# Attention value layout split by batch, per-batch output matmuls into one PSUM bank, and earlier release of the input buffer and one context bank

A Trainium2 kernel in raw Bass, reviewed for correctness before it was run.

## The reference

~~~python
import numpy as np
import jax
import jax.numpy as jnp
def _softmax(x, axis=-1):
    return jax.nn.softmax(x, axis=axis)
def _gelu(x):
    return jax.nn.gelu(x, approximate=True)
def _silu(x):
    return jax.nn.silu(x)
def _sigmoid(x):
    return jax.nn.sigmoid(x)
def _layernorm(x, axis=-1, eps=1e-05):
    m = jnp.mean(x, axis=axis, keepdims=True)
    v = jnp.var(x, axis=axis, keepdims=True)
    return (x - m) / jnp.sqrt(v + eps)
def _scatter_add(tgt, idx, src, axis=0):
    return tgt.at[idx].add(src)
def _segment_sum(src, seg, n):
    return jax.ops.segment_sum(src, seg, n)
kernel_name = 'mk_decoder_postln_d1_seqx_r8_c645d6'
def setup_inputs(seed: int=0):
    np.random.seed(seed)
    _w = jnp.asarray
    def _rec_inputs():
        import jax
        import jax.numpy as jnp
        _rk = jax.random.key(seed)
        x = 7.22e-05 + 1 * jax.random.normal(jax.random.fold_in(_rk, 1), (32, 64, 256), jnp.float32)
        _lenS = 64 - jax.random.randint(jax.random.fold_in(_rk, 7), (32,), 0, max(1, 64 // 4) + 1, jnp.int32)
        _lenS2 = 64 - jax.random.randint(jax.random.fold_in(_rk, 8), (32,), 0, max(1, 64 // 4) + 1, jnp.int32)
        _ctx_512P = jax.random.normal(jax.random.fold_in(_rk, 11), (32, 16, 64), jnp.float32)
        _ctx_512c = jax.random.dirichlet(jax.random.fold_in(_rk, 511), 0.3 * jnp.ones((16,), jnp.float32), (32, 64))
        _ctx_512t = jnp.einsum('bsk,bkd->bsd', _ctx_512c, _ctx_512P)
        _ctx_512t = _ctx_512t * jax.lax.rsqrt(jnp.mean(jnp.square(_ctx_512t)) + 1e-12) * 0.953939
        ctx_512 = -0.000514642 + 1.00011 * (_ctx_512t + 0.3 * jax.random.normal(jax.random.fold_in(_rk, 611), (32, 64, 64), jnp.float32))
        return (x, ctx_512)
    x, ctx_512 = _rec_inputs()
    def _L0_attn_setup():
        import jax, jax.numpy as jnp
        import numpy as np
        HIDDEN = 256
        NUM_HEADS = 16
        HEAD_DIM = HIDDEN // NUM_HEADS
        QB = 127.0
        EPS = 1e-05
        ROPE_BASE = 10000.0
        def _ste(x, xq):
            return x + jax.lax.stop_gradient(xq - x)
        def bitlinear(x, w):
            s = jnp.mean(jnp.abs(w)) + EPS
            wq = jnp.clip(jnp.round(w / s), -1.0, 1.0) * s
            wq = _ste(w, wq)
            g = jnp.max(jnp.abs(x), axis=-1, keepdims=True) + EPS
            xq = jnp.clip(jnp.round(x * (QB / g)), -QB, QB) * (g / QB)
            xq = _ste(x, xq)
            return jnp.einsum('...i,oi->...o', xq, wq)
        def _rotate_half(x):
            x1, x2 = jnp.split(x, 2, axis=-1)
            return jnp.concatenate([-x2, x1], axis=-1)
        def apply_rope(q, k):
            S, D = (q.shape[-2], q.shape[-1])
            inv_freq = 1.0 / ROPE_BASE ** (jnp.arange(0, D, 2, dtype=jnp.float32) / D)
            t = jnp.arange(S, dtype=jnp.float32)
            freqs = jnp.outer(t, inv_freq)
            emb = jnp.concatenate([freqs, freqs], axis=-1)
            cos, sin = (jnp.cos(emb), jnp.sin(emb))
            q = q * cos + _rotate_half(q) * sin
            k = k * cos + _rotate_half(k) * sin
            return (q, k)
        key = jax.random.key(seed)
        k0, k1, k2, k3, k4 = jax.random.split(key, 5)
        B, S = (2, 256)
        hidden_states = jax.random.normal(k0, (B, S, HIDDEN), dtype=jnp.float32)
        init_scale = 0.02
        w_q = jax.random.normal(k1, (HIDDEN, HIDDEN), dtype=jnp.float32) * init_scale
        w_k = jax.random.normal(k2, (HIDDEN, HIDDEN), dtype=jnp.float32) * init_scale
        w_v = jax.random.normal(k3, (HIDDEN, HIDDEN), dtype=jnp.float32) * init_scale
        w_o = jax.random.normal(k4, (HIDDEN, HIDDEN), dtype=jnp.float32) * init_scale
        return {'hidden_states': hidden_states, 'w_q': w_q, 'w_k': w_k, 'w_v': w_v, 'w_o': w_o}
    _L0_attn_all = _L0_attn_setup()
    _L0_attn_in = {k: v for k, v in _L0_attn_all.items() if k in ('w_q', 'w_k', 'w_v', 'w_o')}
    del _L0_attn_all
    def _L0_xattn_setup():
        import jax, jax.numpy as jnp
        import numpy as np
        B, S, E = (2, 256, 256)
        QH, KVH = (32, 8)
        D = E // QH
        G = QH // KVH
        DROPOUT = 1.0
        key = jax.random.key(seed)
        k1, k2, k3 = jax.random.split(key, 3)
        q = jax.random.normal(k1, (B, S, E), dtype=jnp.float32)
        k = jax.random.normal(k2, (B, S, E // G), dtype=jnp.float32)
        v = jax.random.normal(k3, (B, S, E // G), dtype=jnp.float32)
        return {'q': q, 'k': k, 'v': v}
    _L0_xattn_all = _L0_xattn_setup()
    _L0_xattn_in = {k: v for k, v in _L0_xattn_all.items() if k in ()}
    del _L0_xattn_all
    def _L0_ffn_setup():
        import jax, jax.numpy as jnp
        import numpy as np
        TOP_K = 2
        NUM_EXPERTS = 8
        ROUTE_SCALE = 1.0
        key = jax.random.key(seed)
        ks = jax.random.split(key, 8)
        bs, slen, dim, hidden, E = (4, 128, 256, 128, NUM_EXPERTS)
        s = 0.02
        return {'x': jax.random.normal(ks[0], (bs, slen, dim), jnp.float32), 'gate_w': jax.random.normal(ks[1], (E, dim), jnp.float32) * s, 'w1': jax.random.normal(ks[2], (E, hidden, dim), jnp.float32) * s, 'w2': jax.random.normal(ks[3], (E, dim, hidden), jnp.float32) * s, 'w3': jax.random.normal(ks[4], (E, hidden, dim), jnp.float32) * s, 'ws1': jax.random.normal(ks[5], (hidden, dim), jnp.float32) * s, 'ws2': jax.random.normal(ks[6], (dim, hidden), jnp.float32) * s, 'ws3': jax.random.normal(ks[7], (hidden, dim), jnp.float32) * s}
    _L0_ffn_all = _L0_ffn_setup()
    _L0_ffn_in = {k: v for k, v in _L0_ffn_all.items() if k in ('gate_w', 'w1', 'w2', 'w3', 'ws1', 'ws2', 'ws3')}
    del _L0_ffn_all
    return {'x': x, 'ctx_512': ctx_512, 'L0_attn_w_q': _L0_attn_in['w_q'], 'L0_attn_w_k': _L0_attn_in['w_k'], 'L0_attn_w_v': _L0_attn_in['w_v'], 'L0_attn_w_o': _L0_attn_in['w_o'], 'L0_ffn_gate_w': _L0_ffn_in['gate_w'], 'L0_ffn_w1': _L0_ffn_in['w1'], 'L0_ffn_w2': _L0_ffn_in['w2'], 'L0_ffn_w3': _L0_ffn_in['w3'], 'L0_ffn_ws1': _L0_ffn_in['ws1'], 'L0_ffn_ws2': _L0_ffn_in['ws2'], 'L0_ffn_ws3': _L0_ffn_in['ws3']}
def reference(x, ctx_512, L0_attn_w_q, L0_attn_w_k, L0_attn_w_v, L0_attn_w_o, L0_ffn_gate_w, L0_ffn_w1, L0_ffn_w2, L0_ffn_w3, L0_ffn_ws1, L0_ffn_ws2, L0_ffn_ws3):
    import jax
    import jax.numpy as jnp
    def _L0_attn_ref(hidden_states, w_q, w_k, w_v, w_o):
        import jax, jax.numpy as jnp
        import numpy as np
        HIDDEN = 256
        NUM_HEADS = 16
        HEAD_DIM = HIDDEN // NUM_HEADS
        QB = 127.0
        EPS = 1e-05
        ROPE_BASE = 10000.0
        def _ste(x, xq):
            return x + jax.lax.stop_gradient(xq - x)
        def bitlinear(x, w):
            s = jnp.mean(jnp.abs(w)) + EPS
            wq = jnp.clip(jnp.round(w / s), -1.0, 1.0) * s
            wq = _ste(w, wq)
            g = jnp.max(jnp.abs(x), axis=-1, keepdims=True) + EPS
            xq = jnp.clip(jnp.round(x * (QB / g)), -QB, QB) * (g / QB)
            xq = _ste(x, xq)
            return jnp.einsum('...i,oi->...o', xq, wq)
        def _rotate_half(x):
            x1, x2 = jnp.split(x, 2, axis=-1)
            return jnp.concatenate([-x2, x1], axis=-1)
        def apply_rope(q, k):
            S, D = (q.shape[-2], q.shape[-1])
            inv_freq = 1.0 / ROPE_BASE ** (jnp.arange(0, D, 2, dtype=jnp.float32) / D)
            t = jnp.arange(S, dtype=jnp.float32)
            freqs = jnp.outer(t, inv_freq)
            emb = jnp.concatenate([freqs, freqs], axis=-1)
            cos, sin = (jnp.cos(emb), jnp.sin(emb))
            q = q * cos + _rotate_half(q) * sin
            k = k * cos + _rotate_half(k) * sin
            return (q, k)
        B, S, H = hidden_states.shape
        scale = 1.0 / np.sqrt(HEAD_DIM)
        def split_heads(x):
            return x.reshape(B, S, NUM_HEADS, HEAD_DIM).transpose(0, 2, 1, 3)
        q = split_heads(bitlinear(hidden_states, w_q))
        k = split_heads(bitlinear(hidden_states, w_k))
        v = split_heads(bitlinear(hidden_states, w_v))
        q, k = apply_rope(q, k)
        attn_scores = jnp.einsum('bhqd,bhkd->bhqk', q, k) * scale
        attn_weights = jax.nn.softmax(attn_scores, axis=-1)
        ctx = jnp.einsum('bhqk,bhkd->bhqd', attn_weights, v)
        ctx = ctx.transpose(0, 2, 1, 3).reshape(B, S, H)
        return bitlinear(ctx, w_o)
    def _L0_xattn_ref(q, k, v):
        import jax, jax.numpy as jnp
        import numpy as np
        B, S, E = (2, 256, 256)
        QH, KVH = (32, 8)
        D = E // QH
        G = QH // KVH
        DROPOUT = 1.0
        b, s, _ = q.shape
        qh = q.reshape(b, s, KVH, G, D).transpose(0, 2, 3, 1, 4)
        kh = k.reshape(b, s, KVH, D).transpose(0, 2, 1, 3)
        vh = v.reshape(b, s, KVH, D).transpose(0, 2, 1, 3)
        scale = 1.0 / jnp.sqrt(jnp.float32(D))
        scores = jnp.einsum('bkgsd,bktd->bkgst', qh, kh) * scale
        attn = jax.nn.softmax(scores, axis=-1) / DROPOUT
        out = jnp.einsum('bkgst,bktd->bkgsd', attn, vh)
        return out.transpose(0, 3, 1, 2, 4).reshape(b, s, E)
    def _L0_ffn_ref(x, gate_w, w1, w2, w3, ws1, ws2, ws3):
        import jax, jax.numpy as jnp
        import numpy as np
        TOP_K = 2
        NUM_EXPERTS = 8
        ROUTE_SCALE = 1.0
        bs, slen, dim = x.shape
        xf = x.reshape(-1, dim)
        logits = (xf @ gate_w.T).astype(jnp.float32)
        scores = jax.nn.sigmoid(logits)
        top_scores, sel_idx = jax.lax.top_k(scores, TOP_K)
        top_scores = top_scores * ROUTE_SCALE
        routed = jnp.zeros_like(xf)
        for k in range(TOP_K):
            xs = xf * top_scores[:, k][:, None]
            h1 = jnp.einsum('td,ehd->teh', xs, w1)
            h3 = jnp.einsum('td,ehd->teh', xs, w3)
            h = jax.nn.silu(h1) * h3
            onehot = jax.nn.one_hot(sel_idx[:, k], NUM_EXPERTS, dtype=h.dtype)
            routed = routed + jnp.einsum('teh,te,edh->td', h, onehot, w2)
        shared = jax.nn.silu(xf @ ws1.T) * (xf @ ws3.T) @ ws2.T
        out = (shared + routed).reshape(bs, slen, dim)
        return out
    x = _layernorm(x + _L0_attn_ref(x, L0_attn_w_q, L0_attn_w_k, L0_attn_w_v, L0_attn_w_o), axis=-1)
    x = _layernorm(x + _L0_xattn_ref(x, ctx_512, ctx_512), axis=-1)
    x = _layernorm(x + _L0_ffn_ref(x, L0_ffn_gate_w, L0_ffn_w1, L0_ffn_w2, L0_ffn_w3, L0_ffn_ws1, L0_ffn_ws2, L0_ffn_ws3), axis=-1)
    return x
_drawn_inputs = setup_inputs
def setup_inputs(seed=0):
    import zlib
    import numpy as np
    out = dict(_drawn_inputs(seed))
    spreads = {}
    factors = {'L0_attn_w_q': 8.0,
     'L0_attn_w_k': 8.0,
     'L0_attn_w_v': 8.0,
     'L0_attn_w_o': 8.0,
     'L0_ffn_gate_w': 8.0,
     'L0_ffn_w1': 8.0,
     'L0_ffn_w2': 8.0,
     'L0_ffn_w3': 8.0,
     'L0_ffn_ws1': 4.839,
     'L0_ffn_ws2': 4.749,
     'L0_ffn_ws3': 4.768}
    for name, (base, spread) in spreads.items():
        noise = np.random.default_rng([zlib.crc32(name.encode()), seed]).standard_normal(out[name].shape)
        drawn = base * np.exp(spread * noise) if base else spread * noise
        out[name] = jnp.asarray(drawn.astype(out[name].dtype))
    for name, factor in factors.items():
        out[name] = (out[name] * factor).astype(out[name].dtype)
    return out
~~~

## The kernel before

This version passed the check below.

Parts that the change does not touch are left out, as marked.

~~~python
from contextlib import ExitStack
import concourse.bass as bass
import numpy as np
from concourse import mybir
F32 = mybir.dt.float32
F32R = mybir.dt.float32r
F16 = mybir.dt.float16
BF16 = mybir.dt.bfloat16
ALU = mybir.AluOpType
ACT = mybir.ActivationFunctionType
AX = mybir.AxisListType
RMAX = bass.bass_isa.ReduceOp.max
RADD = bass.bass_isa.ReduceOp.add
P = 128
SEQ = 64
HID = 256
KC = HID // P
NE = 8
NB = 5
SH = 16
SD = HID // SH
SP_ = SH // 2
XP = 16
XD = 8
EPS = 1e-5
QB = 127.0
MAGIC = 12582912.0
TINY = 1e-30
WA = 2 * 2 * SD + 2
WB = 2 * 2 * XD + 2
C_IDENT = 0
C_SELA = C_IDENT + P
C_SELB = C_SELA + SP_ * P
C_DUP = C_SELB + XP * P
C_COS = C_DUP + P
C_SIN = C_COS + SD
C_MASKA = C_SIN + SD
C_HALF = C_MASKA + 2
C_RANK = C_HALF + 2
C_END = C_RANK + NE
def constants():
    c = np.zeros((P, C_END), np.float32)
    c[:, C_IDENT:C_IDENT + P] = np.eye(P)
    col = np.arange(P)
    for pair in range(SP_):
        for part in range(2):
            c[part * SH + 2 * pair + col // SEQ, C_SELA + pair * P + col] = -1.0
    for pair in range(XP):
        for part in range(2):
            c[part * 2 * XP + 2 * pair + col // SEQ, C_SELB + pair * P + col] = -1.0
    for b in range(2):
        c[b * SEQ + col % SEQ, C_DUP + col] = 1.0
# ... lines 53 to 65 left out
def decoder_layer(nc, x, x_perm, ctx_in, wq, wk, wv, wo, gate, w1, w2, w3, ws1, ws2, ws3, const, out):
    ntiles = x.shape[0]
    with ExitStack() as stack:
        def sb(name, shape, dt=F32):
            return stack.enter_context(nc.sbuf_tensor(name, shape, dt))
        def bank(name):
            return stack.enter_context(nc.psum_tensor(name, [P, 512], F32))
        def sem(name):
            return stack.enter_context(nc.semaphore(name))
# ... lines 75 to 104 left out
        COLS = (2 * NE + 2) * P + NE
# ... lines 106 to 114 left out
        xres = sb("xres", [P, HID])
        ga = sb("ga", [P, 12])
        gall = sb("gall", [P, 1])
        gv = sb("gv", [P, 2])
        rnd = sb("rnd", [P, HID])
        xq = sb("xq", [P, HID], BF16)
        xqT = sb("xqT", [P, KC, P], BF16)
        rope_c = sb("rope_c", [P, 2 * HID])
        rope_s = sb("rope_s", [P, 2 * HID])
        rope = sb("rope", [P, 2 * HID])
        qk_parts = sb("qk_parts", [P, 2 * SP_, 4, 32], F16)
        gvd = sb("gvd", [P, 2])
        vA = sb("vA", [P, SP_, WA])
        qs = sb("qs", [P, SP_, P], F16)
        ks = sb("ks", [P, SP_, 2, 2, SEQ], F16)
        mA = sb("mA", [P, SH])
        mpA = sb("mpA", [P, P], BF16)
        mTA = sb("mTA", [P, P], BF16)
        probsA = sb("probsA", [P, SP_, P])
        rsA = sb("rsA", [P, SH])
        att = sb("att", [P, HID])
        rnd2 = sb("rnd2", [P, HID])
        xq2 = sb("xq2", [P, HID], BF16)
        xq2T = sb("xq2T", [P, KC, P], BF16)
        resA = sb("resA", [P, HID])
        stA = sb("stA", [P, 12])
        x1 = sb("x1", [P, HID])
        ctxt = sb("ctxt", [P, SEQ])
        ctxd = sb("ctxd", [P, 2, SEQ])
        gb = sb("gb", [P, 8])
        call = sb("call", [P, 1])
        cnorm = sb("cnorm", [P, SEQ])
        c_parts = sb("c_parts", [P, 8 * (P + XD)], F16)
        x_parts = sb("x_parts", [P, 8, 4, 32], F16)
        vB = sb("vB", [P, 4, WB])
        xs = sb("xs", [P, 8, P], F16)
        cs = sb("cs", [P, 2, 2, 4, SEQ], F16)
        mB = sb("mB", [P, 2 * XP])
        mpB = sb("mpB", [P, P], BF16)
        mTB = sb("mTB", [P, P], BF16)
        probsB = sb("probsB", [P, XP, P])
        rsB = sb("rsB", [P, 2 * XP])
        attB = sb("attB", [P, HID])
        resB = sb("resB", [P, HID])
        stB = sb("stB", [P, 12])
        x2 = sb("x2", [P, HID])
        xTh = sb("xTh", [P, KC, P], F32R)
# ... lines 162 to 173 left out
        PA = [bank("PA0"), bank("PA1")]
        PB = [bank("PB0"), bank("PB1")]
        UP = [bank("UP0"), bank("UP1")]
        TR = bank("TR")
        ACC = bank("ACC")
# ... lines 179 to 234 left out
        def each(ap, n, d):
            return ap.rearrange("p (n o) -> p n o", o=1).broadcast_to([P, n, d])
        def heads(ap, d):
            return ap.rearrange("p (h d) -> p h d", d=d)
        LEFT_HI, LEFT_LO = slice(0, 3, 2), slice(1, 4, 2)
        RIGHT_HI, RIGHT_LO = slice(0, 4, 3), slice(1, 3)
# ... lines 241 to 253 left out
        def rows(dram, t):
            if isinstance(t.base, int):
                n = t.base + t.shift
                return dram[n:n + 1].rearrange("a p c -> (a p) c")
            return dram[bass.ds(t.base + t.shift, 1)].rearrange("a p c -> (a p) c")
        block = stack.enter_context(nc.Block())
        @block.sync
        def _(sp):
            sp.dma_start(cst[:], const).then_inc(ld_cst, 16)
            for n, w in enumerate((wq, wk, wv, wo)):
                sp.dma_start(watt[:, n], w).then_inc(ld_att[n], 16)
            def load_x(t):
                if t.later:
                    sp.wait_ge(xq_ready, at(t, xq_ready, 0))
                sp.dma_start(xin[:], rows(x, t)).then_inc(xin_ld, 16)
            def load_residual(t):
                if t.later:
                    sp.wait_ge(resA_ready, at(t, resA_ready, 0))
                sp.dma_start(xres[:], rows(x_perm, t)).then_inc(xres_ld, 16)
            def load_context(t):
                if t.later:
                    sp.wait_ge(c_ready, at(t, c_ready, 0))
                sp.dma_start(ctxt[:], rows(ctx_in, t)).then_inc(ctxt_ld, 16)
            def load_context_v(t):
                if t.later:
                    sp.wait_ge(vB_ready, at(t, vB_ready, 0))
                for half in range(2):
                    sp.dma_start(ctxd[half * SEQ:(half + 1) * SEQ],
                                 rows(ctx_in, t).rearrange("(b k) d -> k b d", b=2)).then_inc(ctxd_ld, 16)
            def store(t):
                sp.wait_ge(y_ready, at(t, y_ready, 1))
                sp.dma_start(rows(out, t), y[:]).then_inc(y_out, 16)
            load_x(Tile(0))
            load_residual(Tile(0))
            load_context(Tile(0))
            load_context_v(Tile(0))
            for kc in range(KC):
                view = w13[:, kc, 0:NE * 2 * P].rearrange("p (b m n) -> p b m n", b=NE // 2, m=2)
                for m, w in enumerate((w1, w3)):
                    sp.dma_start(view[:, :, m], w[kc].rearrange("p (b n) -> p b n", b=NE // 2)).then_inc(ld_ffn, 16)
                for m, w in enumerate((ws1, ws3)):
                    first = (2 * NE + m) * P
                    sp.dma_start(w13[:, kc, first:first + P], w[kc]).then_inc(ld_ffn, 16)
            sp.dma_start(w13[:, :, (2 * NE + 2) * P:], gate).then_inc(ld_ffn, 16)
            sp.dma_start(w2f[:, 0:NE], w2).then_inc(ld_ffn, 16)
            sp.dma_start(w2f[:, NE], ws2).then_inc(ld_ffn, 16)
            load_x(Tile(1))
            load_x(Tile(2))
# ... lines 302 to 317 left out
            for n in (3, 2, 1):
                store(Tile(ntiles - n))
            sp.wait_ge(y_out, 16 * ntiles)
        FFN_LOADS = 16 * (4 * KC + 3)
        @block.vector
        def _(dve):
            V = nc.vector
            V.memset(neghalf[:], -0.5)
            V.memset(negone[:], -1.0)
            V.memset(mpA[:], 0.0)
            V.memset(mpB[:], 0.0)
            V.memset(vA[:], 0.0)
            V.memset(c_parts[:], 0.0)
            V.memset(vB[:], 0.0).then_inc(set_up, 1)
            dve.wait_ge(set_up, 1)
            for v, w in ((vA, WA), (vB, WB)):
                V.memset(v[0:SEQ, :, w - 2:w - 1], 1.0)
                last = V.memset(v[SEQ:P, :, w - 1:w], 1.0)
            last.then_inc(set_up, 1)
            for k in range(4):
                dve.wait_ge(ld_att[k], 16)
                V.tensor_reduce(wabs[:, k:k + 1], watt[:, k].rearrange("p k n -> p (k n)"), axis=AX.X, op=ALU.add,
                                apply_absolute_value=True).then_inc(wabs_ready, 1)
            dve.wait_ge(wsum_ready, 1)
            links = 0
            def wlink(ins):
                nonlocal links
                links += 1
                ins.then_inc(wchain, 1)
                dve.wait_ge(wchain, links)
            wlink(V.tensor_scalar(wscale[:], wsum[:], 1.0 / (HID * HID), EPS, ALU.mult, ALU.add))
            wlink(V.reciprocal(winv[:], wscale[:]))
            dest = (wqk[:, :, 0:HID], wqk[:, :, HID:2 * HID], wv_t[:], wo_t[:])
            def ternary(k):
# ... lines 352 to 356 left out
            ternary(1)
            src = wqk[:].rearrange("p k (h two d) -> p (k h) two d", two=2, d=SD // 2)
            rot = wqk_rot[:].rearrange("p k (h two d) -> p (k h) two d", two=2, d=SD // 2)
            V.tensor_copy(rot[:, :, 0], src[:, :, 1])
            V.tensor_copy(rot[:, :, 1], src[:, :, 0])
            wlink(V.tensor_tensor(score_c[:], wscale[:, 0:1], wscale[:, 1:2], ALU.mult))
            wlink(V.tensor_scalar(score_c[:], score_c[:], 1.0 / (QB * QB * SD ** 0.5), None, ALU.mult))
            wlink(V.tensor_scalar(v_c[:], wscale[:, 2:3], 1.0 / QB, None, ALU.mult))
            V.tensor_scalar(o_c[:], wscale[:, 3:4], 1.0 / QB, None, ALU.mult).then_inc(watt_ready, 1)
            def ternary_v_o():
                ternary(2)
                ternary(3)
                dve.sem_inc(watt_ready, 1)
            def low_parts_w13(kc):
                dve.wait_ge(ffn_hi, kc + 1)
                V.tensor_tensor(w13l[:, kc], w13[:, kc], w13h[:, kc].bitcast(F32), ALU.subtract).then_inc(ffn_lo, 1)
            def inverse_sums(banks, w, rs, n):
                for k in range(2):
                    last = V.reciprocal(rs[:, k * 2 * n:(k + 1) * 2 * n].rearrange("p (q h) -> p q h", h=2),
                                        heads(banks[k][:, 0:n * w], w)[:, :, w - 2:w])
                return last
            def divide(banks, w, rs, n, d, dst):
                for k in range(2):
                    for b in range(2):
                        half = slice(b * SEQ, (b + 1) * SEQ)
                        o = heads(banks[k][half, 0:n * w], w)[:, :, 2 * b * d:2 * (b + 1) * d]
                        inverse = rs[half, k * 2 * n:(k + 1) * 2 * n].rearrange("p (q h o) -> p q h o", h=2, o=1)
                        last = V.tensor_tensor(
                            dst[half, k * P:(k + 1) * P].rearrange("p (q h d) -> p q h d", h=2, d=d),
                            o.rearrange("p q (h d) -> p q h d", h=2), inverse.broadcast_to([SEQ, n, 2, d]), ALU.mult)
                return last
            def sums(t, st, res, res_ready, bn):
                dve.wait_ge(res_ready, at(t, res_ready, 1))
                V.bn_stats(st[:, 0:6], res[:]).then_inc(bn, 1)
            def mean_variance(t, st, bn, var_ready):
                dve.wait_ge(bn, at(t, bn, 1))
                settle(dve)
                V.bn_aggr(st[:, 6:8], st[:, 0:6]).then_inc(var_ready, 1)
            def quantise(t):
                link = chain(dve, t, quant)
                dve.wait_ge(xin_ld, at(t, xin_ld, 16))
                link(V.tensor_reduce(ga[:, 0:1], xin[:], axis=AX.X, op=ALU.max, apply_absolute_value=True))
                if t.later:
                    dve.wait_ge(scales, at(t, scales, 0))
                V.tensor_scalar(ga[:, 1:2], ga[:, 0:1], EPS, None, ALU.add).then_inc(g_ready, 1)
                link(V.tensor_scalar(ga[:, 2:3], ga[:, 0:1], EPS, 1.0 / QB, ALU.add, ALU.mult))
                link(V.reciprocal(ga[:, 2:3], ga[:, 2:3]))
                if t.later:
                    dve.wait_ge(xq_ready, at(t, xq_ready, 0))
                V.tensor_scalar(rnd[:], xin[:], ga[:, 2:3], MAGIC, ALU.mult, ALU.add).then_inc(rnd_ready, 1)
            def rope_parts(t):
                dve.wait_ge(scales, at(t, scales, 1))
# ... lines 409 to 415 left out
            def mask_k(t):
                dve.wait_ge(ks_ps, at(t, ks_ps, 1))
                if t.later:
                    dve.wait_ge(eA_ps, at(t, eA_ps, 0))
                V.tensor_scalar(ks[:, :, :, 0].rearrange("p h b t -> p (h b) t"), heads(PA[1][:].bitcast(F16), SEQ),
                                cst[:, C_MASKA:C_MASKA + 1], None, ALU.mult).then_inc(ks_even, 1)
            def maxima_a(t):
                for k in range(2):
                    dve.wait_ge(sA_ps, at(t, sA_ps, k + 1))
                    V.tensor_reduce(mA[:, k * 8:k * 8 + 8], heads(PA[k][:], SEQ), axis=AX.X,
                                    op=ALU.max).then_inc(mA_done, 1)
            def high_maxima_a(t):
                dve.wait_ge(mA_done, at(t, mA_done, 2))
                if t.later:
                    dve.wait_ge(mTA_ps, at(t, mTA_ps, 0))
                V.tensor_copy(mpA[:, 0:SH], mA[:]).then_inc(mhA_ready, 1)
            def low_maxima_a(t):
                dve.wait_ge(mhA_ready, at(t, mhA_ready, 1))
                V.tensor_tensor(mpA[:, SH:2 * SH], mA[:], mpA[:, 0:SH], ALU.subtract).then_inc(mpA_ready, 1)
            def normalise_a(t):
                dve.wait_ge(oA_ps, at(t, oA_ps, 1))
                inverse_sums(PA, WA, rsA, SP_ // 2).then_inc(rsA_ready, 1)
                dve.wait_ge(rsA_ready, at(t, rsA_ready, 1))
                divide(PA, WA, rsA, SP_ // 2, SD, att).then_inc(att_ready, 1)
            def quantise_att(t):
                dve.wait_ge(att_ready, at(t, att_ready, 1))
                link = chain(dve, t, quant2)
                link(V.tensor_reduce(ga[:, 8:9], att[:], axis=AX.X, op=ALU.max, apply_absolute_value=True))
                link(V.tensor_scalar(ga[:, 9:10], ga[:, 8:9], EPS, 1.0 / QB, ALU.add, ALU.mult))
                link(V.reciprocal(ga[:, 9:10], ga[:, 9:10]))
                V.tensor_scalar(ga[:, 10:11], ga[:, 8:9], EPS, o_c[:, 0:1], ALU.add, ALU.mult)
                if t.later:
                    dve.wait_ge(xq2_ready, at(t, xq2_ready, 0))
                V.tensor_scalar(rnd2[:], att[:], ga[:, 9:10], MAGIC, ALU.mult, ALU.add).then_inc(rnd2_ready, 1)
            def residual_a(t):
                dve.wait_ge(wo_ps, at(t, wo_ps, 1))
# ... lines 452 to 457 left out
            def context_max(t):
# ... lines 459 to 461 left out
                V.tensor_reduce(gb[:, 0:1], ctxt[:], axis=AX.X, op=ALU.max,
                                apply_absolute_value=True).then_inc(cmax_ready, 1)
            def copy_context(t):
                dve.wait_ge(cs_ps, at(t, cs_ps, 1))
                if t.later:
                    dve.wait_ge(eB_ps, at(t, eB_ps, 0))
                V.tensor_copy(cs[:].rearrange("p c b h t -> p (c b h t)"), PB[1][:].bitcast(F16)).then_inc(cs_ready, 1)
            def maxima_b(t, ks_):
                for k in ks_:
                    dve.wait_ge(sB_ps, at(t, sB_ps, k + 1))
                    V.tensor_reduce(mB[:, k * 8:k * 8 + 8], heads(PB[k % 2][:], SEQ), axis=AX.X,
                                    op=ALU.max).then_inc(mB_done, 1)
            def high_maxima_b(t):
                dve.wait_ge(mB_done, at(t, mB_done, 4))
                if t.later:
                    dve.wait_ge(mTB_ps, at(t, mTB_ps, 0))
                V.tensor_copy(mpB[:, 0:2 * XP], mB[:]).then_inc(mhB_ready, 1)
            def low_maxima_b(t):
                dve.wait_ge(mhB_ready, at(t, mhB_ready, 1))
                V.tensor_tensor(mpB[:, 2 * XP:4 * XP], mB[:], mpB[:, 0:2 * XP], ALU.subtract).then_inc(mpB_ready, 1)
            def normalise_b(t):
                dve.wait_ge(oB_ps, at(t, oB_ps, 1))
                inverse_sums(PB, WB, rsB, XP // 2).then_inc(rsB_ready, 1)
                dve.wait_ge(rsB_ready, at(t, rsB_ready, 1))
                if t.later:
                    dve.wait_ge(resB_ready, at(t, resB_ready, 0))
                divide(PB, WB, rsB, XP // 2, XD, attB).then_inc(attB_ready, 1)
            def x_low(t):
                dve.wait_ge(xTh_ready, at(t, xTh_ready, 1))
                V.tensor_tensor(xTl[:], TR[:, 0:HID].rearrange("p (k t) -> p k t", k=KC), xTh[:].bitcast(F32),
                                ALU.subtract).then_inc(xTl_ready, 1)
            def top2(t):
                link = chain(dve, t, route)
                scores, top, key, ktop = rt[:, 0], rt[:, 1], rt[:, 2], rt[:, 3]
                rank = cst[:, C_RANK:C_RANK + NE]
                dve.wait_ge(gate_th, at(t, gate_th, 1))
                link(V.tensor_scalar(scores, tanh_g[:], 0.5, 0.5, ALU.mult, ALU.add))
                settle(dve)
                link(V.max(top, scores))
# ... lines 501 to 615 left out
        def _(act):
            S = nc.scalar
# ... lines 618 to 622 left out
            def high_parts():
# ... lines 624 to 626 left out
                S.copy(w2h[:], w2f[:]).then_inc(ffn_hi, 1)
            def normalise(dst, res, st):
                return S.activation(dst, res, ACT.Identity, scale=st[:, 8:9], bias=st[:, 10:11])
            def round_x(t):
                act.wait_ge(rnd_ready, at(t, rnd_ready, 1))
                if t.later:
                    act.wait_ge(xqT_ps, at(t, xqT_ps, 0))
                S.activation(xq[:], rnd[:], ACT.Copy, bias=-MAGIC).then_inc(xq_ready, 1)
            def round_att(t):
                act.wait_ge(rnd2_ready, at(t, rnd2_ready, 1))
# ... lines 637 to 639 left out
            def copy_xqT(t):
                act.wait_ge(xqT_ps, at(t, xqT_ps, 1))
                if t.later:
                    act.wait_ge(v_ps, at(t, v_ps, 0))
                S.copy(xqT[:], PA[0][:, 0:P].bitcast(BF16).rearrange("p (k t) -> p k t", k=KC)).then_inc(xqT_ready, 1)
            def qk_high(t):
                act.wait_ge(rope_sum, at(t, rope_sum, 1))
                if t.later:
                    act.wait_ge(ks_ps, at(t, ks_ps, 0))
                S.copy(qk_parts[:, 0:SP_, LEFT_HI], twice(rope[:, 0:HID], SP_)).then_inc(qk_hi, 1)
                S.copy(qk_parts[:, SP_:2 * SP_, RIGHT_HI], twice(rope[:, HID:2 * HID], SP_)).then_inc(qk_hi, 1)
            def v_heads(t):
                act.wait_ge(v_ps, at(t, v_ps, 1))
                S.copy(gvd[:], PA[1][:, 0:2]).then_inc(gvd_ready, 1)
                act.wait_ge(gvd_ready, at(t, gvd_ready, 1))
                if t.later:
                    act.wait_ge(oA_ps, at(t, oA_ps, 0))
                for h in range(2):
                    half = slice(h * SEQ, (h + 1) * SEQ)
                    for b in range(2):
                        last = S.activation(vA[half, :, (2 * b + h) * SD:(2 * b + h + 1) * SD], heads(PA[0][half, b * P:(b + 1) * P], SD),
                                            ACT.Copy, scale=gvd[half, b:b + 1])
                last.then_inc(v_ready, 1)
            def copy_stacks_a(t):
                act.wait_ge(qs_ps, at(t, qs_ps, 1))
                if t.later:
                    act.wait_ge(eA_ps, at(t, eA_ps, 0))
                S.copy(qs[:], heads(PA[0][:].bitcast(F16), P)).then_inc(qs_ready, 1)
                act.wait_ge(ks_even, at(t, ks_even, 1))
                S.activation(ks[:, :, :, 1].rearrange("p h b t -> p (h b) t"), heads(PA[1][:].bitcast(F16), SEQ), ACT.Copy,
                             scale=cst[:, C_MASKA + 1:C_MASKA + 2]).then_inc(ks_odd, 1)
            def copy_maxima_a(t):
                act.wait_ge(mTA_ps, at(t, mTA_ps, 1))
                if t.later:
                    act.wait_ge(eA_ps, at(t, eA_ps, 0))
                S.copy(mTA[:], PA[0][:, 0:P // 2].bitcast(BF16)).then_inc(mTA_ready, 1)
            def exp_a(t):
                if t.later:
# ... lines 678 to 695 left out
            def copy_stacks_b(t):
                act.wait_ge(xs_ps, at(t, xs_ps, 1))
                if t.later:
                    act.wait_ge(eB_ps, at(t, eB_ps, 0))
                S.copy(xs[:], heads(PB[0][:].bitcast(F16), P)).then_inc(xs_ready, 1)
            def copy_maxima_b(t):
                act.wait_ge(mTB_ps, at(t, mTB_ps, 1))
                if t.later:
                    act.wait_ge(eB_ps, at(t, eB_ps, 0))
                S.copy(mTB[:], PB[0][:, 0:P // 2].bitcast(BF16)).then_inc(mTB_ready, 1)
            def exp_b(t, banks):
                if t.later and 0 in banks:
                    act.wait_ge(oB_ps, at(t, oB_ps, 0))
                for k in banks:
                    act.wait_ge(eB_ps, at(t, eB_ps, k + 1))
                    S.activation(probsB[:, 4 * k:4 * k + 4].rearrange("p h t -> p (h t)"), PB[k % 2][:], ACT.Exp,
                                 scale=gb[:, 3:4]).then_inc(probsB_ready, 1)
            def x_high(t):
                act.wait_ge(xT_ps, at(t, xT_ps, 1))
# ... lines 715 to 804 left out
        def _(pool):
            G = nc.gpsimd
            pool.wait_ge(wabs_ready, 4)
            G.partition_all_reduce(wsum[:], wabs[:], P, RADD).then_inc(wsum_ready, 1)
            pool.wait_ge(wsum_ready, 1)
            pool.wait_ge(set_up, 2)
            def low_parts_w2(experts):
                pool.wait_ge(ffn_hi, KC + 1)
# ... lines 813 to 850 left out
            def k_low(t):
                pool.wait_ge(qk_hi, at(t, qk_hi, 2))
                G.tensor_tensor(qk_parts[:, SP_:2 * SP_, RIGHT_LO], twice(rope[:, HID:2 * HID], SP_),
                                qk_parts[:, SP_:2 * SP_, RIGHT_HI], ALU.subtract).then_inc(k_lo, 1)
            def largest_c(t):
                pool.wait_ge(cmax_ready, at(t, cmax_ready, 1))
# ... lines 857 to 861 left out
            def context_parts(t):
                pool.wait_ge(call_ready, at(t, call_ready, 1))
                if t.later:
                    pool.wait_ge(probsB_ready, at(t, probsB_ready, 0))
                    pool.wait_ge(cs_ps, at(t, cs_ps, 0))
                settle(pool)
# ... lines 868 to 871 left out
                pool.wait_ge(cscale, at(t, cscale, 2))
                G.tensor_tensor(cnorm[:], ctxt[:], gb[:, 2:3].broadcast_to([P, SEQ]), ALU.mult).then_inc(cscale, 1)
                parts = c_parts[:].rearrange("p (g w) -> p g w", w=P + XD)[:, :, 0:P].rearrange(
                    "p g (a d) -> p g a d", a=4)[:, :, :, 0:XD]
                source = cnorm[:].rearrange("p (g o d) -> p g o d", o=1, d=XD).broadcast_to([P, 8, 2, XD])
                pool.wait_ge(cscale, at(t, cscale, 3))
                settle(pool)
                G.tensor_copy(parts[:, :, RIGHT_HI], source).then_inc(c_high, 1)
                pool.wait_ge(c_high, at(t, c_high, 1))
                G.tensor_tensor(parts[:, :, RIGHT_LO], source, parts[:, :, RIGHT_HI], ALU.subtract).then_inc(c_ready, 1)
            def context_v(t):
                pool.wait_ge(ctxd_ld, at(t, ctxd_ld, 32))
                pool.wait_ge(x1_lo, at(t, x1_lo, 1))
                if t.later:
                    pool.wait_ge(oB_ps, at(t, oB_ps, 0))
                settle(pool)
                for h in range(2):
                    for b in range(2):
                        last = G.tensor_copy(vB[h * SEQ:(h + 1) * SEQ, :, (2 * b + h) * XD:(2 * b + h + 1) * XD],
                                             ctxd[h * SEQ:(h + 1) * SEQ, b].rearrange(
                                                 "p (q two d) -> p q two d", two=2, d=XD)[:, :, h])
                last.then_inc(vB_ready, 1)
                pool.wait_ge(vB_ready, at(t, vB_ready, 1))
            def x1_low(t):
                pool.wait_ge(x1_hi, at(t, x1_hi, 1))
                G.tensor_tensor(x_parts[:, :, LEFT_LO], twice(x1[:], 8), x_parts[:, :, LEFT_HI],
                                ALU.subtract).then_inc(x1_lo, 1)
            def residual_b(t):
                pool.wait_ge(attB_ready, at(t, attB_ready, 1))
                if t.later:
                    pool.wait_ge(x2_ready, at(t, x2_ready, 0))
                G.tensor_tensor(resB[:], attB[:], x1[:], ALU.add).then_inc(resB_ready, 1)
            def turn(n, a, b, c, d):
                if a:
# ... lines 906 to 929 left out
        def _(pe):
            T = nc.tensor
            pe.wait_ge(cst16, 1)
            pe.wait_ge(set_up, 2)
            pe.wait_ge(watt_ready, 1)
            def transpose_xq(t):
                pe.wait_ge(xq_ready, at(t, xq_ready, 1))
                if t.later:
                    pe.wait_ge(att_ready, at(t, att_ready, 0))
                for k in range(KC):
                    last = T.transpose(PA[0][:, 0:P].bitcast(BF16)[:, k * P:(k + 1) * P], xq[:, k * P:(k + 1) * P], identb[:])
# ... lines 941 to 947 left out
            def project_v(t):
# ... lines 949 to 955 left out
                pe.wait_ge(scales, at(t, scales, 1))
                T.matmul(PA[1][:, 0:2], dup, gv[:], start=True, stop=True).then_inc(v_ps, 1)
            def stack_a(t):
                pe.wait_ge(q_lo, at(t, q_lo, 1))
# ... lines 960 to 969 left out
            def scores_a(t):
                pe.wait_ge(qs_ready, at(t, qs_ready, 1))
                pe.wait_ge(ks_odd, at(t, ks_odd, 1))
                for pair in range(SP_):
                    for b in range(2):
                        first = pair % 4 * P
                        last = T.matmul(PA[pair // 4][b * SEQ:(b + 1) * SEQ, first:first + P],
                                        qs[:, pair, b * SEQ:(b + 1) * SEQ], ks[:, pair, b].rearrange("p h t -> p (h t)"),
                                        start=True, stop=True)
                    if pair % 4 == 3:
                        last.then_inc(sA_ps, 1)
            def transpose_maxima_a(t):
                pe.wait_ge(mpA_ready, at(t, mpA_ready, 1))
                T.transpose(PA[0][:, 0:P // 2].bitcast(BF16), mpA[:], identb[:]).then_inc(mTA_ps, 1)
            def exponents_a(t):
                pe.wait_ge(mTA_ready, at(t, mTA_ready, 1))
                for pair in range(SP_):
                    first = pair % 4 * P
                    T.matmul(PA[pair // 4][:, first:first + P], selA[:, pair * P:(pair + 1) * P], mTA[:],
                             start=True, stop=False)
                    for b in range(2):
                        last = T.matmul(PA[pair // 4][:, first + b * SEQ:first + (b + 1) * SEQ],
                                        ks[:, pair, b].rearrange("p h t -> p (h t)"), qs[:, pair, b * SEQ:(b + 1) * SEQ],
                                        start=False, stop=(b == 1))
                    if pair % 4 == 3:
                        last.then_inc(eA_ps, 1)
            def attend_a(t):
                pe.wait_ge(probsA_ready, at(t, probsA_ready, 2))
                for pair in range(SP_):
                    first = pair % 4 * WA
                    last = T.matmul(PA[pair // 4][:, first:first + WA], probsA[:, pair], vA[:, pair], start=True, stop=True)
                last.then_inc(oA_ps, 1)
            def transpose_xq2(t, older):
                pe.wait_ge(xq2_ready, at(t, xq2_ready, 1))
                if older:
                    pe.wait_ge(hTl_ready, at(older, hTl_ready, NB))
                for k in range(KC):
                    last = T.transpose(TR[:, 0:P].bitcast(BF16)[:, k * P:(k + 1) * P], xq2[:, k * P:(k + 1) * P], identb[:])
                last.then_inc(xq2T_ps, 1)
            def project_out(t):
                pe.wait_ge(xq2T_ready, at(t, xq2T_ready, 1))
                for k in range(KC):
                    last = T.matmul(TR[:, 0:HID], xq2T[:, k], wo_t[:, k], start=(k == 0), stop=(k == KC - 1))
                last.then_inc(wo_ps, 1)
            def stack_context(t):
                pe.wait_ge(c_ready, at(t, c_ready, 1))
                if t.later:
                    pe.wait_ge(attB_ready, at(t, attB_ready, 0))
                dst = PB[1][:].bitcast(F16).rearrange("p (c b h t) -> p c b h t", c=2, b=2, h=4)
                for c in range(2):
                    for h in range(4):
                        first = 4 * c * (P + XD) + h * P
                        last = T.transpose(dst[:, c, :, h], c_parts[:, first:first + P], ident16[:])
                last.then_inc(cs_ps, 1)
            def stack_x1(t):
                pe.wait_ge(x1_lo, at(t, x1_lo, 1))
                if t.later:
                    pe.wait_ge(attB_ready, at(t, attB_ready, 0))
                for cg in range(8):
                    last = T.transpose(PB[0][:].bitcast(F16)[:, cg * P:(cg + 1) * P],
                                       x_parts[:, cg].rearrange("p a d -> p (a d)"), ident16[:])
                last.then_inc(xs_ps, 1)
            def scores_b(t, banks):
                if 0 in banks:
                    pe.wait_ge(xs_ready, at(t, xs_ready, 1))
                    pe.wait_ge(cs_ready, at(t, cs_ready, 1))
                for n in banks:
                    if n >= 2:
                        pe.wait_ge(mB_done, at(t, mB_done, n - 1))
# ... lines 1039 to 1045 left out
            def transpose_maxima_b(t):
                pe.wait_ge(mpB_ready, at(t, mpB_ready, 1))
                T.transpose(PB[0][:, 0:P // 2].bitcast(BF16), mpB[:], identb[:]).then_inc(mTB_ps, 1)
            def exponents_b(t, banks):
                if 0 in banks:
                    pe.wait_ge(mTB_ready, at(t, mTB_ready, 1))
                for n in banks:
                    if n >= 2:
                        pe.wait_ge(probsB_ready, at(t, probsB_ready, n - 1))
                    for hp in range(4 * n, 4 * n + 4):
                        c, cg, half = hp // 8, hp // 2, hp % 2
                        first = hp % 4 * P
                        T.matmul(PB[n % 2][:, first:first + P], selB[:, hp * P:(hp + 1) * P], mTB[:], start=True, stop=False)
                        for b in range(2):
                            last = T.matmul(PB[n % 2][:, first + b * SEQ:first + (b + 1) * SEQ],
                                            cs[:, c, b, 2 * half:2 * half + 2].rearrange("p h t -> p (h t)"),
                                            xs[:, cg, b * SEQ:(b + 1) * SEQ], start=False, stop=(b == 1))
                    last.then_inc(eB_ps, 1)
            def attend_b(t):
                pe.wait_ge(probsB_ready, at(t, probsB_ready, 4))
                pe.wait_ge(vB_ready, at(t, vB_ready, 1))
                for hp in range(XP):
                    first = hp % 8 * WB
                    last = T.matmul(PB[hp // 8][:, first:first + WB], probsB[:, hp], vB[:, hp // 8 * 2 + hp % 2],
                                    start=True, stop=True)
                last.then_inc(oB_ps, 1)
            parts = [(a, w, k) for a, w in ((xTh, 0), (xTl, 0), (xTh, 1)) for k in range(KC)]
            def transpose_x2(t, younger, older):
                pe.wait_ge(x2_ready, at(t, x2_ready, 1))
                if younger:
                    pe.wait_ge(resA_ready, at(younger, resA_ready, 1))
                elif older:
                    pe.wait_ge(hTl_ready, at(older, hTl_ready, NB))
                for k in range(KC):
                    last = T.transpose(TR[:, k * P:(k + 1) * P], x2[:, k * P:(k + 1) * P], ident)
                last.then_inc(xT_ps, 1)
            def up(t, m):
                first, w_ = (4 * (m - 1) * P, 4 * P) if m else (2 * NE * P, 2 * P + NE)
                if m == 0:
                    pe.wait_ge(ffn_lo, KC)
# ... lines 1086 to 1088 left out
                for n, (a, w, k) in enumerate(parts):
                    last = T.matmul(UP[m % 2][:, 0:w_], a[:, k], (w13h, w13l)[w][:, k, first:first + w_],
                                    start=(n == 0), stop=(n == 5))
                last.then_inc(up_ps, 1)
# ... lines 1093 to 1176 left out
def kernel(x, ctx_512, L0_attn_w_q, L0_attn_w_k, L0_attn_w_v, L0_attn_w_o, L0_ffn_gate_w, L0_ffn_w1, L0_ffn_w2,
# ... lines 1178 to 1203 left out
    args = [nc.dram_tensor(k, v.shape, mybir.dt.from_np(v.dtype), kind="ExternalInput").ap() for k, v in arrays.items()]
    shape = arrays["x"].shape
    out = nc.dram_tensor("out", shape, F32, kind="ExternalOutput").ap()
# ... lines 1207 to 1210 left out
~~~

## The change

The value operands `vA` and `vB` are stored per batch, with each head's ones column beside its values. A matmul for batch `b` then writes only that batch's 64 output partitions and computes no cross-batch products. All heads of a layer fit in one bank (272 or 288 fp32 columns), so normalisation shrinks to one reciprocal and one multiply over 128 partitions. Since `PB[1]` no longer receives attention output, the next tile's context transposes wait only for the exponentials. The next load of `x` waits only for the last read of `xin`.

~~~diff
--- before.py
+++ after.py
@@ -25,10 +25,8 @@
 EPS = 1e-5
 QB = 127.0
 MAGIC = 12582912.0
 TINY = 1e-30
-WA = 2 * 2 * SD + 2
-WB = 2 * 2 * XD + 2
 C_IDENT = 0
 C_SELA = C_IDENT + P
 C_SELB = C_SELA + SP_ * P
 C_DUP = C_SELB + XP * P
@@ -123,9 +121,9 @@
         rope_s = sb("rope_s", [P, 2 * HID])
         rope = sb("rope", [P, 2 * HID])
         qk_parts = sb("qk_parts", [P, 2 * SP_, 4, 32], F16)
         gvd = sb("gvd", [P, 2])
-        vA = sb("vA", [P, SP_, WA])
+        vA = sb("vA", [P, 2, SP_, 2, SD + 1])
         qs = sb("qs", [P, SP_, P], F16)
         ks = sb("ks", [P, SP_, 2, 2, SEQ], F16)
         mA = sb("mA", [P, SH])
         mpA = sb("mpA", [P, P], BF16)
@@ -145,9 +143,9 @@
         call = sb("call", [P, 1])
         cnorm = sb("cnorm", [P, SEQ])
         c_parts = sb("c_parts", [P, 8 * (P + XD)], F16)
         x_parts = sb("x_parts", [P, 8, 4, 32], F16)
-        vB = sb("vB", [P, 4, WB])
+        vB = sb("vB", [P, 2, 4, 2, XD + 1])
         xs = sb("xs", [P, 8, P], F16)
         cs = sb("cs", [P, 2, 2, 4, SEQ], F16)
         mB = sb("mB", [P, 2 * XP])
         mpB = sb("mpB", [P, P], BF16)
@@ -263,9 +261,9 @@
             for n, w in enumerate((wq, wk, wv, wo)):
                 sp.dma_start(watt[:, n], w).then_inc(ld_att[n], 16)
             def load_x(t):
                 if t.later:
-                    sp.wait_ge(xq_ready, at(t, xq_ready, 0))
+                    sp.wait_ge(rnd_ready, at(t, rnd_ready, 0))
                 sp.dma_start(xin[:], rows(x, t)).then_inc(xin_ld, 16)
             def load_residual(t):
                 if t.later:
                     sp.wait_ge(resA_ready, at(t, resA_ready, 0))
@@ -329,12 +327,12 @@
             V.memset(vA[:], 0.0)
             V.memset(c_parts[:], 0.0)
             V.memset(vB[:], 0.0).then_inc(set_up, 1)
             dve.wait_ge(set_up, 1)
-            for v, w in ((vA, WA), (vB, WB)):
-                V.memset(v[0:SEQ, :, w - 2:w - 1], 1.0)
-                last = V.memset(v[SEQ:P, :, w - 1:w], 1.0)
-            last.then_inc(set_up, 1)
+            V.memset(vA[0:SEQ, :, :, 0, SD:SD + 1], 1.0)
+            V.memset(vA[SEQ:P, :, :, 1, SD:SD + 1], 1.0)
+            V.memset(vB[0:SEQ, :, :, 0, XD:XD + 1], 1.0)
+            V.memset(vB[SEQ:P, :, :, 1, XD:XD + 1], 1.0).then_inc(set_up, 1)
             for k in range(4):
                 dve.wait_ge(ld_att[k], 16)
                 V.tensor_reduce(wabs[:, k:k + 1], watt[:, k].rearrange("p k n -> p (k n)"), axis=AX.X, op=ALU.add,
                                 apply_absolute_value=True).then_inc(wabs_ready, 1)
@@ -369,23 +367,8 @@
                 dve.sem_inc(watt_ready, 1)
             def low_parts_w13(kc):
                 dve.wait_ge(ffn_hi, kc + 1)
                 V.tensor_tensor(w13l[:, kc], w13[:, kc], w13h[:, kc].bitcast(F32), ALU.subtract).then_inc(ffn_lo, 1)
-            def inverse_sums(banks, w, rs, n):
-                for k in range(2):
-                    last = V.reciprocal(rs[:, k * 2 * n:(k + 1) * 2 * n].rearrange("p (q h) -> p q h", h=2),
-                                        heads(banks[k][:, 0:n * w], w)[:, :, w - 2:w])
-                return last
-            def divide(banks, w, rs, n, d, dst):
-                for k in range(2):
-                    for b in range(2):
-                        half = slice(b * SEQ, (b + 1) * SEQ)
-                        o = heads(banks[k][half, 0:n * w], w)[:, :, 2 * b * d:2 * (b + 1) * d]
-                        inverse = rs[half, k * 2 * n:(k + 1) * 2 * n].rearrange("p (q h o) -> p q h o", h=2, o=1)
-                        last = V.tensor_tensor(
-                            dst[half, k * P:(k + 1) * P].rearrange("p (q h d) -> p q h d", h=2, d=d),
-                            o.rearrange("p q (h d) -> p q h d", h=2), inverse.broadcast_to([SEQ, n, 2, d]), ALU.mult)
-                return last
             def sums(t, st, res, res_ready, bn):
                 dve.wait_ge(res_ready, at(t, res_ready, 1))
                 V.bn_stats(st[:, 0:6], res[:]).then_inc(bn, 1)
             def mean_variance(t, st, bn, var_ready):
@@ -433,11 +416,12 @@
                 dve.wait_ge(mhA_ready, at(t, mhA_ready, 1))
                 V.tensor_tensor(mpA[:, SH:2 * SH], mA[:], mpA[:, 0:SH], ALU.subtract).then_inc(mpA_ready, 1)
             def normalise_a(t):
                 dve.wait_ge(oA_ps, at(t, oA_ps, 1))
-                inverse_sums(PA, WA, rsA, SP_ // 2).then_inc(rsA_ready, 1)
+                o = heads(PA[0][:, 0:SH * (SD + 1)], SD + 1)
+                V.reciprocal(rsA[:].rearrange("p (h o) -> p h o", o=1), o[:, :, SD:SD + 1]).then_inc(rsA_ready, 1)
                 dve.wait_ge(rsA_ready, at(t, rsA_ready, 1))
-                divide(PA, WA, rsA, SP_ // 2, SD, att).then_inc(att_ready, 1)
+                V.tensor_tensor(heads(att[:], SD), o[:, :, 0:SD], each(rsA[:], SH, SD), ALU.mult).then_inc(att_ready, 1)
             def quantise_att(t):
                 dve.wait_ge(att_ready, at(t, att_ready, 1))
                 link = chain(dve, t, quant2)
                 link(V.tensor_reduce(ga[:, 8:9], att[:], axis=AX.X, op=ALU.max, apply_absolute_value=True))
@@ -480,13 +464,15 @@
                 dve.wait_ge(mhB_ready, at(t, mhB_ready, 1))
                 V.tensor_tensor(mpB[:, 2 * XP:4 * XP], mB[:], mpB[:, 0:2 * XP], ALU.subtract).then_inc(mpB_ready, 1)
             def normalise_b(t):
                 dve.wait_ge(oB_ps, at(t, oB_ps, 1))
-                inverse_sums(PB, WB, rsB, XP // 2).then_inc(rsB_ready, 1)
+                o = heads(PB[0][:, 0:2 * XP * (XD + 1)], XD + 1)
+                V.reciprocal(rsB[:].rearrange("p (h o) -> p h o", o=1), o[:, :, XD:XD + 1]).then_inc(rsB_ready, 1)
                 dve.wait_ge(rsB_ready, at(t, rsB_ready, 1))
                 if t.later:
                     dve.wait_ge(resB_ready, at(t, resB_ready, 0))
-                divide(PB, WB, rsB, XP // 2, XD, attB).then_inc(attB_ready, 1)
+                V.tensor_tensor(heads(attB[:], XD), o[:, :, 0:XD], each(rsB[:], 2 * XP, XD),
+                                ALU.mult).then_inc(attB_ready, 1)
             def x_low(t):
                 dve.wait_ge(xTh_ready, at(t, xTh_ready, 1))
                 V.tensor_tensor(xTl[:], TR[:, 0:HID].rearrange("p (k t) -> p k t", k=KC), xTh[:].bitcast(F32),
                                 ALU.subtract).then_inc(xTl_ready, 1)
@@ -656,9 +642,9 @@
                     act.wait_ge(oA_ps, at(t, oA_ps, 0))
                 for h in range(2):
                     half = slice(h * SEQ, (h + 1) * SEQ)
                     for b in range(2):
-                        last = S.activation(vA[half, :, (2 * b + h) * SD:(2 * b + h + 1) * SD], heads(PA[0][half, b * P:(b + 1) * P], SD),
+                        last = S.activation(vA[half, b, :, h, 0:SD], heads(PA[0][half, b * P:(b + 1) * P], SD),
                                             ACT.Copy, scale=gvd[half, b:b + 1])
                 last.then_inc(v_ready, 1)
             def copy_stacks_a(t):
                 act.wait_ge(qs_ps, at(t, qs_ps, 1))
@@ -886,9 +872,9 @@
                     pool.wait_ge(oB_ps, at(t, oB_ps, 0))
                 settle(pool)
                 for h in range(2):
                     for b in range(2):
-                        last = G.tensor_copy(vB[h * SEQ:(h + 1) * SEQ, :, (2 * b + h) * XD:(2 * b + h + 1) * XD],
+                        last = G.tensor_copy(vB[h * SEQ:(h + 1) * SEQ, b, :, h, 0:XD],
                                              ctxd[h * SEQ:(h + 1) * SEQ, b].rearrange(
                                                  "p (q two d) -> p q two d", two=2, d=XD)[:, :, h])
                 last.then_inc(vB_ready, 1)
                 pool.wait_ge(vB_ready, at(t, vB_ready, 1))
@@ -995,10 +981,13 @@
                         last.then_inc(eA_ps, 1)
             def attend_a(t):
                 pe.wait_ge(probsA_ready, at(t, probsA_ready, 2))
                 for pair in range(SP_):
-                    first = pair % 4 * WA
-                    last = T.matmul(PA[pair // 4][:, first:first + WA], probsA[:, pair], vA[:, pair], start=True, stop=True)
+                    first = pair * 2 * (SD + 1)
+                    for b in range(2):
+                        last = T.matmul(PA[0][b * SEQ:(b + 1) * SEQ, first:first + 2 * (SD + 1)],
+                                        probsA[:, pair, b * SEQ:(b + 1) * SEQ],
+                                        vA[:, b, pair].rearrange("p h d -> p (h d)"), start=True, stop=True)
                 last.then_inc(oA_ps, 1)
             def transpose_xq2(t, older):
                 pe.wait_ge(xq2_ready, at(t, xq2_ready, 1))
                 if older:
@@ -1013,9 +1002,9 @@
                 last.then_inc(wo_ps, 1)
             def stack_context(t):
                 pe.wait_ge(c_ready, at(t, c_ready, 1))
                 if t.later:
-                    pe.wait_ge(attB_ready, at(t, attB_ready, 0))
+                    pe.wait_ge(probsB_ready, at(t, probsB_ready, 0))
                 dst = PB[1][:].bitcast(F16).rearrange("p (c b h t) -> p c b h t", c=2, b=2, h=4)
                 for c in range(2):
                     for h in range(4):
                         first = 4 * c * (P + XD) + h * P
@@ -1064,11 +1053,14 @@
             def attend_b(t):
                 pe.wait_ge(probsB_ready, at(t, probsB_ready, 4))
                 pe.wait_ge(vB_ready, at(t, vB_ready, 1))
                 for hp in range(XP):
-                    first = hp % 8 * WB
-                    last = T.matmul(PB[hp // 8][:, first:first + WB], probsB[:, hp], vB[:, hp // 8 * 2 + hp % 2],
-                                    start=True, stop=True)
+                    first = hp * 2 * (XD + 1)
+                    for b in range(2):
+                        last = T.matmul(PB[0][b * SEQ:(b + 1) * SEQ, first:first + 2 * (XD + 1)],
+                                        probsB[:, hp, b * SEQ:(b + 1) * SEQ],
+                                        vB[:, b, hp // 8 * 2 + hp % 2].rearrange("p h d -> p (h d)"),
+                                        start=True, stop=True)
                 last.then_inc(oB_ps, 1)
             parts = [(a, w, k) for a, w in ((xTh, 0), (xTl, 0), (xTh, 1)) for k in range(KC)]
             def transpose_x2(t, younger, older):
                 pe.wait_ge(x2_ready, at(t, x2_ready, 1))
~~~

## The check

The check is the build for the chip, then a run in the instruction-level simulator with its race detector on. The run must end, and the outputs must be finite and agree with the reference within bounds. The ways it can end:

A. it passes
B. a data race: two accesses to the same memory (SBUF, PSUM or DRAM) that nothing orders, a PSUM bank conflict among them
C. a semaphore race: a wait that different increments can meet, or an increment or clear that is not ordered with a wait and can change what the wait sees
D. deadlock or hang: instructions wait on each other for ever, whether the build finds the cycle, the simulator stops, or the run times out
E. NaN or inf turns up in an output or on the way
F. wrong values: finite, but they differ from the reference by more than the check allows
G. a read of memory that was never written or still holds another tile's data, or an access out of bounds
H. the build refuses the kernel: no space, an operand or instruction that the hardware rules do not allow, or a check of the builder such as low-precision accumulation
I. the chip stops the program with an error

## The review, before the run

**Bank `PB[1]`, the relaxed wait.** `stack_context` now waits for `at(t, probsB_ready, 0)` instead of `attB_ready`.
- In the previous tile `PB[1]` holds the context stack, scores 1 and 3, and exponents 1 and 3. `attend_b` now writes `PB[0]` only.
- The last reader is the `exp_b` activation for k = 3, which carries the fourth `probsB_ready` increment. The wait therefore needs all four increments of every earlier tile, so the bank is drained.
- The DVE reads of that bank in `maxima_b` come earlier, through `mB_done`, the maxima transpose and the exponents.
- The old wait did not cover anything else visible. `stack_x1` keeps its own `attB_ready` wait for `PB[0]`, `copy_context` waits for `eB_ps` before rewriting `cs`, and `exp_b` waits for `oB_ps`.
- Even if `normalise_b` on `PB[0]` overlapped the new transposes in `PB[1]`, that would be no conflict. Those are different banks.

**`xin`, the other relaxed wait.** `load_x` waits for `rnd_ready`.
- The visible readers are the `tensor_reduce`, closed by `link`, and the `tensor_scalar` into `rnd`, which itself increments `rnd_ready`. Both have finished when the DMA starts.
- `round_x` reads `rnd`, and `quantise` still waits for `xq_ready` before overwriting `rnd`.
- The residual has its own `xres`.
- DVE has passed its `xin_ld` wait for that tile before `rnd_ready`, so increments of two loads cannot mix. A reader of `xin` in the omitted lines is the only opening left.

**Bank `PA[0]` and `PB[0]` reuse.**
- `attend_a` waits for both `probsA_ready` increments, so the exponents in both banks have been read. `attend_b` waits for four.
- The next tile's `transpose_xq` waits for `att_ready`, and `stack_x1` waits for `attB_ready`.

**PSUM extents and written bits.**
- Layer A uses 8 × 34 = 272 columns and layer B uses 16 × 18 = 288, both within 512.
- Each output is a single `start=True, stop=True` matmul, so clearing another column's bits loses no partial sum. The Trainium skill's PSUM page says such a start clears bits and not data.
- The halves 0–63 and 64–127 lie in separate quadrants, and DVE reads only columns that both halves wrote.

**Indices.**
- `probsA` is [(h t), pair, (b q)]. The stationary slice `b*SEQ:(b+1)*SEQ` gives 64 output rows, which land at partitions `b*SEQ`.
- The moving row `vA[:, b, pair]` has 17 columns per head: 16 values and one sum. Key half h is nonzero only in block h.
- Column `pair*34 + h*17 + d` becomes head `2*pair + h`, the same order as the old `divide`. Layer B gives `hp*18 + h*9 + d`, then `hp*16 + h*8 + d` in `attB`, also unchanged.
- The kv index `hp // 8 * 2 + hp % 2` is unchanged.

**Initialisation and reuse of `vA` and `vB`.**
- Both are zeroed, and `set_up` reaches 1 and then 2, as the Pool and PE waits expect.
- The ones go to column `SD` or `XD`, while later writers touch only `0:SD` or `0:XD`, so the ones survive every tile.
- Rewrites wait for `oA_ps` and `oB_ps`, raised by the last matmul of the doubled loops, one increment per tile as before.

**DVE operands.** Each multiply has one PSUM input and one broadcast SBUF input. The reciprocal-to-multiply dependency keeps the `rsA_ready` and `rsB_ready` waits. The old partition-half operands are gone.

**Space.** `vA` grows by 64 bytes per partition and `vB` by 32, which is negligible.

**Build.** `WA`, `WB`, `inverse_sums` and `divide` have no visible use left.

**Numerics.** Each sum has the same nonzero terms as before. The extra terms are exact zeros times finite probabilities.

**Least trust.** The fp32 matmul with M = 64 and output starting at partition 64. `scores_a` already uses that placement, but with F16 operands. The Trainium skill's TensorE page takes the column tile from the output's start partition and names no dtype limit for plain fp32. A builder rule against it would be the likeliest surprise, followed by a hidden reader of `xin`.

Chances: A 0.88, B 0.04, C 0.01, D 0.01, E 0.005, F 0.02, G 0.005, H 0.025, I 0.005.
Forecast: A.

## The result

The version passed the check.

## Why

The version passed, as the one before it did. These two runs are the only evidence. The orderings below are read from the code.

**`PB[1]` between tiles.** `stack_context` now waits with `pe.wait_ge(probsB_ready, at(t, probsB_ready, 0))`. `exp_b` raises `probsB_ready` once for each of its four reads, and the reads with k = 1 and k = 3 take `PB[k % 2]` = `PB[1]`. Read as its uses suggest, `at(t, …, 0)` asks for every increment of the earlier tiles, so both reads are over.

The wait suffices because `attend_b` now writes `PB[0][b * SEQ:(b + 1) * SEQ, first:first + 2 * (XD + 1)]` for every `hp`. Had `PB[hp // 8]` stayed, this shorter wait alone would not have covered `normalise_b` reading attention output there. `stack_x1` keeps its `attB_ready` wait, which orders its writes after the reads of the output in `PB[0]`.

**One bank for all heads.** Layer A needs 8 × 2 × 17 = 272 fp32 columns and layer B 16 × 2 × 9 = 288, against 512. `attend_a` waits for `probsA_ready` at 2 and `attend_b` for `probsB_ready` at 4, so all exponents in the bank have been read before it is overwritten. Each output is one `start=True, stop=True` matmul, so no open partial sum shares the bank.

**`xin`.** `load_x` waits for `rnd_ready`. The last visible reader of `xin` is the `tensor_scalar` into `rnd`, which carries that increment itself. Moving the wait one step earlier, to `g_ready`, would have let the DMA overwrite `xin` while that instruction still had to read it. `rnd` keeps its own guard, the `xq_ready` wait in `quantise`.

**Values and sums.** For batch b the stationary operand is `probsA[:, pair, b * SEQ:(b + 1) * SEQ]`, and its 64 columns become the output partitions of the same b. The moving operand is `vA[:, b, pair]`, so query and value batches agree. Head `2 * pair + h` starts at column `pair * 34 + h * 17`, and this is how `heads(PA[0][:, 0:SH * (SD + 1)], SD + 1)` reads it. Reading `vA[:, 1 - b, pair]` instead would have paired each query batch with the other batch's values, which gives finite, wrong numbers.

**Ones columns.** They sit at index `SD` or `XD`, and `v_heads` and `context_v` write only `0:SD` and `0:XD`. The setup memsets therefore last through every tile. A per-tile write one column wider would have destroyed the softmax sums from the first tile on.

**What is not settled.** The definition of `at`, the engines' calling order and any reader of `xin` in the omitted lines cannot be read here. The pass is consistent with them but does not show them. Whether either relaxed wait ever let work overlap, or saved time, was not run as a measurement. Variants with one wait restored were not run.

## On a chip

The pass leaves open the timing and the numerics on silicon, for instance the table-based `exp`, which the Trainium skill's page on ScalarE reports as measurably short of fp32-exact. The new placement, an fp32 matmul with 64 output partitions starting at 64, was accepted by the build and the simulator; a run on a chip is not shown.

## The review in hindsight

The forecast was right. The deciding step was to tie the shorter wait on `PB[1]` to the change in `attend_b`: all 288 columns now go to `PB[0]`, so the fourth `probsB_ready` increment closes the last read of `PB[1]`. The `xin` step was equally sound, since the instruction that raises `rnd_ready` is itself the last visible reader.

The place given the least trust, an fp32 matmul with its output at partition 64, turned out to be accepted. Naming `scores_a` as a precedent while noting that its operands are F16 was the right degree of caution.

One phrase is loose. Under numerics the review speaks of "extra terms" that are exact zeros. They are not new with this version: the contraction ran over the same 128 key rows before, with the same zero blocks in `vA` and `vB`. What the change drops is whole output columns, the cross-batch products that `divide` never read. The conclusion does not depend on it.

## What to carry to other kernels

When a wait is moved to an earlier event, list every reader and writer of the buffer or bank in its earlier use, on every engine, and check that each is ordered to finish before the new event. If the shorter wait by itself covers the earlier use only because another instruction changed its target, as `attend_b` did here, check the two edits as a pair. When a layout changes, follow one element from the write through the matmul operand to the read of the result, and check that constants set once lie outside every per-tile write.
